# A change to a kernel

A Trainium2 kernel in raw Bass. Each change is traced through the code before it is run; then its result is given, and at the end why.

## The inputs

From the reference program:

~~~python
kernel_name = 'mk_pixart_seq_d4_seqx_r8_9d4382'
~~~

The reference program's inputs, by name, type and shape:

~~~text
x: float32 [16, 56, 128]
cond_1024: float32 [16, 128]
ctx_1024: float32 [16, 1500, 128]
L0_xcond_ln_gamma: float32 [128]
L0_xcond_ln_beta: float32 [128]
L0_xcond_Wq: float32 [128, 128]
L0_xcond_Wk: float32 [128, 128]
L0_xcond_Wv: float32 [128, 128]
L0_xcond_router_W: float32 [384, 3]
L0_xcond_router_b: float32 [3]
L0_xcond_e_w1: float32 [3, 384, 256]
L0_xcond_e_b1: float32 [3, 256]
L0_xcond_e_w2: float32 [3, 256, 128]
L0_xcond_e_b2: float32 [3, 128]
L0_xcond_gate_w1: float32 [384, 128]
L0_xcond_gate_b1: float32 [128]
L0_xcond_gate_w2: float32 [128, 128]
L0_xcond_gate_b2: float32 [128]
L0_xcond_out_w: float32 [128, 128]
L0_xcond_out_b: float32 [128]
L1_xcond_Wq: float32 [128, 128]
L1_xcond_bq: float32 [128]
L1_xcond_Wkv: float32 [128, 256]
L1_xcond_bkv: float32 [256]
L1_xcond_Wp: float32 [128, 128]
L1_xcond_bp: float32 [128]
L1_xcond_Wss_q: float32 [128, 256]
L1_xcond_bss_q: float32 [256]
L1_xcond_Wss_kv: float32 [128, 256]
L1_xcond_bss_kv: float32 [256]
L2_xcond_W_mod: float32 [128, 768]
L2_xcond_b_mod: float32 [768]
L2_xcond_W_qkv: float32 [128, 384]
L2_xcond_b_qkv: float32 [384]
L2_xcond_W_proj: float32 [128, 128]
L2_xcond_b_proj: float32 [128]
L2_xcond_W_qc: float32 [128, 128]
L2_xcond_b_qc: float32 [128]
L2_xcond_W_kvc: float32 [128, 256]
L2_xcond_b_kvc: float32 [256]
L2_xcond_W_cproj: float32 [128, 128]
L2_xcond_b_cproj: float32 [128]
L2_xcond_W_mlp1: float32 [128, 512]
L2_xcond_b_mlp1: float32 [512]
L2_xcond_W_mlp2: float32 [512, 128]
L2_xcond_b_mlp2: float32 [128]
L3_xcond_ln1_g: float32 [128]
L3_xcond_ln1_b: float32 [128]
L3_xcond_aff1_w: float32 [128, 256]
L3_xcond_aff1_b: float32 [256]
L3_xcond_ln2_g: float32 [128]
L3_xcond_ln2_b: float32 [128]
L3_xcond_aff2_w: float32 [128, 256]
L3_xcond_aff2_b: float32 [256]
L3_xcond_sa_qw: float32 [128, 128]
L3_xcond_sa_qb: float32 [128]
L3_xcond_sa_kw: float32 [128, 128]
L3_xcond_sa_kb: float32 [128]
L3_xcond_sa_vw: float32 [128, 128]
L3_xcond_sa_vb: float32 [128]
L3_xcond_sa_ow: float32 [128, 128]
L3_xcond_sa_ob: float32 [128]
L3_xcond_ca_qw: float32 [128, 128]
L3_xcond_ca_qb: float32 [128]
L3_xcond_ca_kw: float32 [128, 128]
L3_xcond_ca_kb: float32 [128]
L3_xcond_ca_vw: float32 [128, 128]
L3_xcond_ca_vb: float32 [128]
L3_xcond_ca_ow: float32 [128, 128]
L3_xcond_ca_ob: float32 [128]
L3_xcond_ffn_w1: float32 [128, 512]
L3_xcond_ffn_b1: float32 [512]
L3_xcond_ffn_w2: float32 [512, 128]
L3_xcond_ffn_b2: float32 [128]
~~~

## The kernel

This version passes the check below. Parts that the changes do not touch are left out, as marked.

~~~python
from collections import namedtuple
from contextlib import ExitStack
import concourse.bass as bass
from concourse import mybir
F32 = mybir.dt.float32
F16 = mybir.dt.float16
ALU = mybir.AluOpType
ACT = mybir.ActivationFunctionType
AX = mybir.AxisListType
B, T, D = 16, 56, 128
S = 1500
C = 12
KC = S // C
NT = 3
TC = C // NT
TK = S // NT
NH, DH = 16, 8
# ... lines 18 to 20 left out
PW = 2 * T
NP = NH // 2
R = B * T
HR = R // 2
RT = R // PW
E = 3
DFF = 4 * D
QUAD = 4
ROWS = 2 + 3 * 2 * DH
VW = 2 * DH + 2
RING = 4
UNITS = NP * NT
SC_RING = 3
MX_BANK, MX_RING = 3, 3
PV_BANK = 6
MISC_BANK = 7
# ... lines 37 to 42 stand in the diff
SLOT_MISC = {0: (True, 8), 1: (False, 0), 2: (False, 1), 3: (False, 2), 4: (False, 3), 6: (False, 4),
             8: (False, 5), 9: (False, 6), 10: (False, 7)}
MAXES = [2, 2, 2, 2, 2, 2, 2, 3, 2, 3, 2, 0]
JOIN_BANK = MX_BANK + 1
CHAIN_MISC = {5: 3, 7: 4}
# ... lines 48 to 52 left out
STACKED = 16 * 2
# ... lines 54 to 79 left out
NORM = [("mean",), ("var",), ("spread",)]
def norm(k):
    return [(kind[0], k) for kind in NORM]
HIDDEN = [("hid", j) for j in range(DFF // D)]
QK = [("q", 0), ("k", 0)]
CHAINS = {
    ("entry", 1): norm(1) + [("cq", 0)],
    ("cross", 1): [("out", 0)] + norm(2) + QK,
    ("self", 2): [("out", 0)] + norm(3) + [("cq", 0)],
    ("cross", 2): [("out", 0)] + norm(4) + HIDDEN + [("ffn", 0)] + norm(5) + QK,
    ("self", 3): [("out", 0), ("cq", 0)],
    ("cross", 3): [("out", 0)] + norm(6) + HIDDEN + [("ffn", 0), ("rows", 0)],
}
MODULATION = {1: (Q_SCALE, Q_SHIFT), 2: (SCALE_A, SHIFT_A), 3: None, 4: (SCALE_M, SHIFT_M), 5: (GAMMA_1, BETA_1),
# ... lines 94 to 102 stand in the diff
    for stage, layer, u in CHAIN_ORDER:
        chain, was = [], None
        for kind, arg in CHAINS[stage, layer]:
            fed = None
            if kind in ("var", "ffn"):
                fed = counted("step_fed_act")
            elif kind in ("spread", "q") or kind == "out" or (kind, arg) == ("hid", 0) or (kind, layer) == ("cq", 1):
# ... lines 110 to 122 stand in the diff
        for n, step in enumerate(chain):
            plan[first + n // 2, CHAIN_SLOTS[n % 2]] = step
# ... lines 125 to 131 stand in the diff
    for b in range(B - 2):
# ... lines 133 to 143 stand in the diff
        def sem(name):
            if name not in sems:
                sems[name] = stack.enter_context(nc.semaphore(name))
            return sems[name]
        def sb(name, shape, dt=F32):
            return stack.enter_context(nc.sbuf_tensor(name, shape, dt))
        PS = stack.enter_context(nc.psum_tensor("PS", [128, 8, 512], F32))
        W = {}
        first_cols = sum(w[name].shape[1] for name in FIRST_WEIGHTS)
        first_w = sb("first_w", [128, first_cols])
        at = 0
        for name in FIRST_WEIGHTS:
            W[name] = first_w[:, at:at + w[name].shape[1]].unsqueeze(1)
            at += w[name].shape[1]
        for name in WEIGHTS:
            if name not in FIRST_WEIGHTS:
                rows, cols = w[name].shape
# ... lines 161 to 163 left out
        place, nv = {}, 0
# ... lines 165 to 174 left out
        std8 = sb("std8", [PW, 2, RT // 2])
        rstd8 = sb("rstd8", [PW, 2, RT // 2])
# ... lines 177 to 190 left out
        eps = sb("eps", [128, 2])
# ... lines 192 to 199 left out
        A = [A_first[:, k, :] for k in range(4)] + [sb(f"A{i}", [128, R]) for i in range(4, 10)]
        CEN, SQ, XH = A[0], A[1], A[3]
        OALL = sb("OALL", [128, R])
# ... lines 203 to 221 left out
        q_all = sb("q_all", [128, QUAD, B, PW], F16)
        q_st = sb("q_st", [128, 2, QUAD, PW], F16)
        q_mx = sb("q_mx", [128, 2, QUAD, PW], F16)
# ... lines 225 to 231 left out
        orec = sb("orec", [128, 2 * T])
# ... lines 233 to 245 left out
        xn_b = A[1][:, 2 * T:6 * T].rearrange("p (a j t) -> p a j t", a=2, j=2)
        v2_b = A[0][0:PW, 0:4 * D].rearrange("p (a s d) -> p a s d", a=2, s=2)
# ... lines 248 to 254 left out
        def ge(eng, name, value=1):
            if not (isinstance(value, int) and value <= 0):
                eng.wait_ge(sem(name), value)
# ... lines 258 to 262 left out
        def ahead(misc, steps, bank):
            for b, k in steps:
                misc((b, 0, b), k, bank)
# ... lines 266 to 273 left out
        def pipeline(first, body):
            def at(b):
                return (b, b // 2, b % 2) if b < B else None
            first()
            for b in range(B):
                body(at(b), at(b + 1), at(b + 2), at(b + 3))
        def ge_ahead(eng, *waits):
            values = [(name, v if isinstance(v, int) else eng.snap(v)) for name, v in waits]
# ... lines 282 to 284 left out
        def ge_known(eng, *waits):
            values = [(name, v if isinstance(v, int) else eng.to_reg(v)) for name, v in waits]
            eng.wait_ge(sem("ident_done"), 1)
            for name, v in values:
                ge(eng, name, v)
        def rows_of(t, b):
            return t[:, bass.ds(b * T, T)]
        def pair(k):
# ... lines 293 to 298 stand in the diff
            return t.rearrange("p (b t) -> p b t", b=HB)
        def hspread(k, u):
            return mod[:, k, HB * u:HB * u + HB].unsqueeze(2).to_broadcast([128, HB, T])
        def by_batch(t):
            return t[:, :].rearrange("p (b t) -> p b t", b=B)
        def spread(k):
            return mod[:, k, :].unsqueeze(2).to_broadcast([128, B, T])
        block = stack.enter_context(nc.Block())
        def cross_of(layer):
            if layer == 1:
                return dict(n=0, norm=0, mod=True, kw=W["L1_xcond_Wkv"][:, 0, 0:D], vw=W["L1_xcond_Wkv"][:, 0, D:2 * D],
# ... lines 310 to 326 left out
        SELF = {
# ... lines 328 to 334 left out
        FFN = {
# ... lines 336 to 339 left out
        LNS = [("x_in", 0), ("x0", 0), ("x1", 1), ("x2_self", 1), ("x2_cross", 1), ("x2", 0), ("x3_cross", 0)]
# ... lines 341 to 348 left out
        def _(sp):
            sp.dma_start(xrows[:, :, :], x.rearrange("b t d -> (b t) d").rearrange("(k p) d -> p k d", p=PW))\
              .then_inc(sem("x_loaded"), 16)
            sp.dma_start(cond_sb[:, :], cond).then_inc(sem("cond_loaded"), 16)
# ... lines 353 to 359 left out
            for layer in range(layers):
                n0 = B * (layer - 1)
                def fetch(dst, b, signal):
                    rows = ctx[bass.ds(b, 1)].rearrange("o (p c) d -> (o p) c d", p=KC)
# ... lines 364 to 421 left out
                def q_stack(u, rows=(0, 1)):
                    lo, hi = HB * u, HB * u + HB
                    sp.wait_ge(sem("q_out"), WRITTEN * (2 * (layer - 1) + u + 1))
                    for a in rows:
                        sp.dma_start(q_all[64 * a + 2:64 * a + ROWS, :, lo:hi, :].rearrange("p k b n -> p k (b n)"),
                                     q_dram[QUAD * a:QUAD * a + QUAD, :, :, lo:hi, :]
                                     .rearrange("k d j b n -> (d j) k (b n)")).then_inc(sem("q_stacked"), 16)
                def q_ready(u):
                    sp.wait_ge(sem("q_stacked"), STACKED * (2 * (layer - 1) + u + 1))
# ... lines 431 to 437 left out
                def q_max(batch):
                    ge(sp, "max_ready", UNITS * (n0 + batch[0] - 1))
                    q_for(batch, q_mx, "q_mx_loaded")
# ... lines 441 to 446 left out
                def first():
                    load((0, 0, 0))
                    load((1, 0, 1))
                    keys_first(0)
                    if layer == 1:
# ... lines 452 to 462 stand in the diff
                    q_max((1, 0, 1))
                def attend(batch, following, behind, third):
                    b, i, p = batch
                    if following:
# ... lines 467 to 471 left out
                    if behind:
                        q_max(behind)
# ... lines 474 to 488 left out
            sp.wait_ge(sem("stored"), 32)
        @block.gpsimd
        def _(pool):
            pool.memset(ident[:, :], 0.0).then_inc(sem("ident_zero"), 1)
            pool.memset(mean_w[:, :], 1.0 / D).then_inc(sem("consts"), 1)
            pool.memset(to_dims[:, :, :], 0.0).then_inc(sem("consts"), 1)
            pool.memset(eps[:, 0:1], 1e-5).then_inc(sem("consts"), 1)
            pool.memset(eps[:, 1:2], 1e-6).then_inc(sem("consts"), 1)
# ... lines 497 to 505 left out
            pool.memset(q_all[:, :, :, :], 0.0).then_inc(sem("consts"), 1)
            pool.wait_ge(sem("consts"), 8)
            def qk_copy(batch):
# ... lines 509 to 511 left out
                pool.tensor_copy(qk_b[:, p, :], rows_of(A[5], b)).then_inc(sem("qk_copied"), 1)
# ... lines 513 to 550 left out
            def cross_copies(layer, rest):
                cr = cross_of(layer)
# ... lines 553 to 590 left out
                def first():
# ... lines 592 to 612 left out
        def _(act):
# ... lines 614 to 616 left out
            def norm_steps(k):
# ... lines 618 to 620 left out
                for u in range(2):
                    act.wait_ge(sem("ln_var"), 2 * k + u + 1)
                    act.activation(std8[:, u, :], PS[0:PW, 4 + u, 0:RT // 2], ACT.Sqrt,
                                   bias=eps[0:PW, LNS[k][1]:LNS[k][1] + 1]).then_inc(sem("ln_std"), 1)
            norm_steps(0)
            act.wait_ge(sem("turned"), 1)
            for u in range(2):
                act.wait_ge(sem("ln_done"), u + 1)
                act.activation(halves(A[4])[:, u, :], halves(XH)[:, u, :], ACT.Identity, scale=col("L0_xcond_ln_gamma"),
                               bias=col("L0_xcond_ln_beta")).then_inc(sem("nx_done"), 1)
# ... lines 631 to 645 left out
            def l0_exp(batch):
                b, i, p, r = batch
                act.wait_ge(sem("neg0_done"), b + 1)
                act.activation(p0[:, p, :].rearrange("q (t k) -> q t k", t=NT), PS[0:T, 3 * p:3 * p + 3, 0:TK], ACT.Exp,
                               bias=neg0[:, p:p + 1], accum_out=sum0[:, p:p + 1]).then_inc(sem("p0_done"), 1)
# ... lines 651 to 671 left out
            def preparation(layer):
                cr = cross_of(layer)
                n0 = B * cr["n"]
                def misc(batch, k, bank=MISC_BANK):
                    b, i, p = batch
                    n = n0 + b
                    kind, t = MISC[k]
                    if kind == "T":
                        act.wait_ge(sem("cxT_ready"), NT * n + t + 1)
                        dst = cxT[:, TK * t:TK * t + TK]
                        if cr["mod"]:
                            if t == 0:
                                act.wait_ge(sem("mod_copied"), b + 1)
                            act.activation(dst, PS[:, bank, 0:TK], ACT.Identity, scale=mod_b[:, p, 0:1],
                                           bias=mod_b[:, p, 1:2]).then_inc(sem("cxT_done"), 1)
                        else:
                            act.activation(dst, PS[:, bank, 0:TK], ACT.Copy).then_inc(sem("cxT_done"), 1)
                    elif kind == "K":
                        act.wait_ge(sem("k_ready"), NT * n + t + 1)
                        ge(act, "k_lo_done", NT * (n - 2) + t + 1)
                        act.activation(k_full[:, p, TK * t:TK * t + TK], PS[:, bank, 0:TK], ACT.Identity, bias=cr["kb"])\
                           .then_inc(sem("k_full_done"), 1)
                    else:
                        act.wait_ge(sem("v_ready"), NT * n + t + 1)
                        act.activation(v_sb[:, p, TC * t:TC * t + TC, :, 0:2 * DH],
                                       PS[0:KC, bank, :].rearrange("p (c r d) -> p c r d", c=TC, r=NP), ACT.Copy)\
                           .then_inc(sem("v_done"), 1)
# ... lines 699 to 705 left out
            for e in range(E):
                act.wait_ge(sem("router_shifted"), e + 1)
                act.activation(A[e][:, :], A[e][:, :], ACT.Exp).then_inc(sem("router_exp"), 1)
            misc1 = preparation(1)
            for k in range(2 * E + 1):
                bias = col("L0_xcond_e_b1", k) if k < 2 * E else col("L0_xcond_gate_b1")
                if layers > 1:
                    ahead(misc1, AHEAD[3 * k:3 * k + 1], DENSE_BANK)
# ... lines 714 to 716 left out
                act.activation(halves(A[7]), pair(1 + k % 2), ACT.Identity, bias=bias).then_inc(sem("hid_z"), 1)
                act.activation(halves(A[8]), pair(1 + k % 2), ACT.Tanh, bias=half[:, k:k + 1], scale=0.5)\
                   .then_inc(sem("hid_tanh"), 1)
                if layers > 1:
                    ahead(misc1, AHEAD[3 * k + 1:3 * k + 3], DENSE_BANK)
            act.wait_ge(sem("gate_ready"), 1)
            act.activation(halves(A[7]), pair(0), ACT.Tanh, bias=half[:, 7:8], scale=0.25).then_inc(sem("gate_tanh"), 1)
# ... lines 724 to 731 stand in the diff
                       .then_inc(sem("step_done_act"), 1)
            def work_on(step):
                if step.kind == "mean":
                    act.wait_ge(sem(step.done[0]), step.done[1])
                    act.activation(sq_h, cen_h, ACT.Square).then_inc(sem("step_fed_act"), 1)
# ... lines 737 to 742 stand in the diff
                ge(act, "q_out", WRITTEN * n)
                ge(act, "dve_consts", DVE_CONSTS)
                act.activation(qh[:, :, h, :], hbatch(cq_h), ACT.Copy, scale=mask[:, h:h + 1]).then_inc(sem("q_high"), 1)
            def cross(layer):
                cr = cross_of(layer)
                n0 = B * cr["n"]
                misc = preparation(layer)
                plan = CROSS_PLAN[layer]
                def shift_rows(batch):
                    b, i, p = batch
                    act.wait_ge(sem(f"q_loaded{p}"), 16 * (B // 2 * cr["n"] + i + 1))
                    act.wait_ge(sem("shift_ready"), n0 + b + 1)
                    act.activation(q_st[64:66, p, :, :], PS[64:66, MX_BANK, 0:QUAD * PW].rearrange("p (k n) -> p k n", k=QUAD),
                                   ACT.Copy).then_inc(sem("shift_done1"), 1)
                def attend(batch, following, behind, _):
                    b, i, p = batch
                    for c in range(C):
# ... lines 760 to 766 left out
                        for u in range(2):
                            act.wait_ge(sem("scores_ready"), 2 * n + u + 1)
                            act.activation(probs[:, c % RING, u * HR:(u + 1) * HR],
                                           PS[0:KC, (2 * c + u) % SC_RING, 0:HR], ACT.Exp).then_inc(sem("exp_done"), 1)
# ... lines 771 to 779 left out
            def self_attention(layer):
                s = SELF[layer][0]
                misc = preparation(layer)
                def exponentials(batch):
# ... lines 784 to 786 left out
                    act.activation(s_sh[p], s_sh[p], ACT.Exp).then_inc(sem("ss_exp"), 1)
                def back(batch):
                    b, i, p = batch
                    n = B * s + b
                    act.wait_ge(sem("spT_ready"), n + 1)
                    ge(act, "spv_ready", n)
# ... lines 793 to 801 stand in the diff
                def both(b, n):
# ... lines 803 to 809 stand in the diff
                    beside(b, 2)
# ... lines 811 to 819 stand in the diff
                cross(1)
            if layers > 2:
                self_attention(2)
                cross(2)
            if layers > 3:
                self_attention(3)
                cross(3)
                whole("cross", 3, 1)
        @block.tensor
        def _(pe):
            mm = pe.matmul
            def linear(dst, weights, rows, signal):
                for u in range(2):
                    for k, (wt, r) in enumerate(zip(weights, rows)):
# ... lines 834 to 842 left out
            def norm_steps(k):
# ... lines 844 to 846 left out
                for u in range(2):
                    mm(pair(0)[:, u, :], mean_w[:, :], halves(X)[:, u, :], start=True, stop=True).then_inc(sem("ln_mean"), 1)
# ... lines 849 to 867 left out
            pe.transpose(PS[:, 7, 0:D], W["L0_xcond_Wk"][:, 0, :], ident[:, :]).then_inc(sem("wkT_ready"), 1)
# ... lines 869 to 943 left out
            def preparation(layer):
                cr = cross_of(layer)
                n0 = B * cr["n"]
                def misc(batch, k, bank=MISC_BANK, behind_step=None):
                    b, i, p = batch
                    n = n0 + b
                    kind, t = MISC[k]
                    if behind_step:
                        pe.wait_ge(sem(behind_step.done[0]), behind_step.done[1])
                    if k == 0:
                        ge(pe, "v_done", NT * n)
                    else:
                        was, wt = MISC[k - 1]
                        if was == "K":
                            pe.wait_ge(sem("k_full_done"), NT * n + wt + 1)
                        else:
                            ge(pe, {"T": "cxT_done", "V": "v_done"}[was], NT * n + wt + 1)
                    if kind == "T":
                        if t == 0:
                            if cr["norm"] is None:
                                pe.wait_ge(sem(f"cx_loaded{p}"), LOADED * (B // 2 * cr["n"] + i + 1))
                            else:
                                pe.wait_ge(sem("cx_normed"), n + 1)
                        for c in range(TC):
                            last = pe.transpose(PS[:, bank, c * KC:(c + 1) * KC], cx[:, p, TC * t + c, :],
                                                ident[0:KC, 0:KC])
                        last.then_inc(sem("cxT_ready"), 1)
                    elif kind == "K":
                        pe.wait_ge(sem("cxT_done"), NT * n + t + 1)
                        mm(PS[:, bank, 0:TK], cr["kw"], cxT[:, TK * t:TK * t + TK], start=True, stop=True)\
                            .then_inc(sem("k_ready"), 1)
                    else:
                        pe.wait_ge(sem("cxT_done"), NT * n + t + 1)
                        for c in range(TC):
                            k0 = (TC * t + c) * KC
                            last = mm(PS[0:KC, bank, c * D:(c + 1) * D], cxT[:, k0:k0 + KC], cr["vw"],
                                      start=True, stop=True)
                        last.then_inc(sem("v_ready"), 1)
# ... lines 982 to 993 left out
            for k in range(2 * E + 1):
# ... lines 995 to 1001 left out
                if k < 2 * E:
                    wts = [w1[:, k // 2, j, (k % 2) * D:(k % 2 + 1) * D] for j in range(3)]
                else:
                    wts = [W["L0_xcond_gate_w1"][:, j, :] for j in range(3)]
# ... lines 1006 to 1023 left out
            def evacuated(layer, batch, k):
                kind, t = MISC[k]
                return {"T": "cxT_done", "K": "k_full_done", "V": "v_done"}[kind], NT * (B * (layer - 1) + batch[0]) + t + 1
            def multiply(step, bank):
                kind, layer, u = step.kind, step.layer, step.u
                f = FFN.get(layer)
                dst = PS[:, bank, 0:HR]
                chain = STEPS[step.stage, layer, u]
                k = chain.index(step)
                if k:
                    pe.wait_ge(sem(chain[k - 1].done[0]), chain[k - 1].done[1])
                if step.fed:
                    pe.wait_ge(sem(step.fed[0]), step.fed[1])
                if step.stage == "entry" and kind == "mean":
                    ge(pe, "x0")
                if kind == "out":
                    wt = cross_of(layer)["ow"] if step.stage == "cross" else SELF[layer][3]
                    last = mm(dst, wt, hcols(A[5], u), start=True, stop=True)
                elif kind == "mean":
                    last = mm(dst, mean_w[:, :], hcols(X, u), start=True, stop=True)
                elif kind == "var":
                    for j in range(RT // 2):
                        last = mm(PS[0:PW, bank, j:j + 1], sq_h[:, j * PW:(j + 1) * PW], mean_w[:, 0:1], start=True, stop=True)
                elif kind == "spread":
                    for j in range(RT // 2):
                        last = mm(PS[:, bank, j * PW:(j + 1) * PW], rstd8[:, u, j:j + 1].to_broadcast([PW, 128]),
                                  ident[0:PW, 0:PW], start=True, stop=True)
                elif kind == "hid":
                    last = mm(dst, W[f[0]][:, 0, step.arg * D:(step.arg + 1) * D], hcols(A[4], u), start=True, stop=True)
                elif kind == "ffn":
                    for j in range(4):
                        last = mm(dst, W[f[2]][:, j, :], hid_h[j], start=(j == 0), stop=(j == 3))
                elif kind == "q":
                    last = mm(dst, SELF[layer + 1][1][0], hcols(A[4], u), start=True, stop=True)
                elif kind == "k":
                    last = mm(dst, SELF[layer + 1][1][1], hcols(A[4], u), start=True, stop=True)
                elif kind == "cq":
                    last = mm(dst, CROSS_Q[layer][0], cq_input(layer, u), start=True, stop=True)
                else:
                    for j in range(RT // 2):
                        last = pe.transpose(PS[0:PW, bank, j * D:(j + 1) * D],
                                            X[:, u * HR + j * PW:u * HR + (j + 1) * PW], ident[:, :])
                last.then_inc(sem("step_ready"), 1)
            def cross(layer):
                cr = cross_of(layer)
                n0 = B * cr["n"]
                plan = CROSS_PLAN[layer]
                if layer > 1:
                    pe.wait_ge(sem("so_out"), B * (layer - 1))
# ... lines 1073 to 1077 left out
                misc = preparation(layer)
                def unit(batch, u, joined=None):
                    b, i, p = batch
                    n = n0 + b
                    if joined is not None and u == 1:
# ... lines 1083 to 1095 stand in the diff
                    b, i, p = batch
                    pe.wait_ge(sem("split_done"), n0 + b + 1)
                    pe.wait_ge(sem("max_done"), UNITS * (n0 + b + 1))
                    for r in range(NP):
                        a, k = r // QUAD, r % QUAD
                        last = mm(PS[64 * a:64 * a + 2, MX_BANK, k * PW:k * PW + PW], msplit[:, r, :],
# ... lines 1102 to 1126 left out
                def scores(batch, c):
                    b, i, p = batch
                    n = C * (n0 + b) + c
                    if c == 0:
                        pe.wait_ge(sem(f"q_loaded{p}"), 16 * (B // 2 * cr["n"] + i + 1))
# ... lines 1132 to 1141 left out
                def first():
# ... lines 1143 to 1145 left out
                def beside(batch, c, behind):
                    step = plan.get((batch[0], c))
                    if step:
                        before = CHAIN_MISC[c]
# ... lines 1150 to 1177 left out
                pipeline(first, attend)
            def self_attention(layer):
                s, wts, _, ow, _ = SELF[layer]
                misc = preparation(layer)
                def turn(batch):
                    b, i, p = batch
                    if b == 0:
                        pe.wait_ge(sem("attn_out"), PAIRS * (layer - 1))
                    ge_ahead(pe, ("ss_exp", B * s + b + 1))
                    for rb in range(NP):
                        last = pe.transpose(PS[0:PW, 4, rb * T:(rb + 1) * T],
                                            s_sh[p][:, 2 * rb:2 * rb + 2, :].rearrange("p h t -> p (h t)"), ident[0:T, 0:T])
                    last.then_inc(sem("spT_ready"), 1)
                def front(batch, before=None):
                    b, i, p = batch
# ... lines 1193 to 1199 stand in the diff
                        if u and before:
                            turn(before)
                            ge(pe, "so_out", n - 1)
                        last = mm(PS[0:T, 2 * p + u, 0:HR], q_b[:, p, :],
                                  km_b[:, p, NP * u:NP * u + NP, :].rearrange("p h t -> p (h t)"), start=True, stop=True)
                    last.then_inc(sem("ss_ready"), 1)
                def values(batch):
                    b, i, p = batch
                    ge_ahead(pe, ("spT_done", B * s + b + 1))
                    for k in range(2):
# ... lines 1210 to 1228 stand in the diff
                    values(b)
                    beside(b, 1)
                    beside(b, 2)
                def back(b):
                    turn(b)
                    ge(pe, "so_out", B * s + b[0])
                    values(b)
# ... lines 1236 to 1242 stand in the diff
            if layers > 2:
                self_attention(2)
                cross(2)
            if layers > 3:
                self_attention(3)
                cross(3)
                pe.wait_ge(sem("attn_out"), 3 * PAIRS)
                whole("cross", 3, 1)
        @block.vector
        def _(dve):
            chain = [0]
            def then(instruction):
                chain[0] += 1
                instruction.then_inc(sem("dve_chain"), 1)
                dve.wait_ge(sem("dve_chain"), chain[0])
            dve.wait_ge(sem("xT_ready"), 1)
            dve.tensor_copy(halves(X), pair(0)).then_inc(sem("x_in"), 1)
            def norm_steps(k):
# ... lines 1261 to 1264 left out
                for u in range(2):
                    dve.wait_ge(sem("ln_std"), 2 * k + u + 1)
                    dve.reciprocal(rstd8[:, u, :], std8[:, u, :]).then_inc(sem("ln_rstd"), 1)
# ... lines 1268 to 1277 left out
            dve.tensor_copy(wkT[:, :], PS[:, 7, 0:D]).then_inc(sem("turned"), 1)
            def modulate(dst, scale, shift, signal, k):
                dve.wait_ge(sem("ln_done"), 2 * (k + 1))
                then(dve.tensor_tensor(by_batch(dst), by_batch(XH), spread(scale), ALU.mult))
                dve.tensor_tensor(by_batch(dst), by_batch(dst), spread(shift), ALU.add).then_inc(sem(signal), 1)
# ... lines 1283 to 1286 left out
            dve.tensor_scalar(siluT[:, :], siluT[:, :], 0.5, None, ALU.mult).then_inc(sem("silu_done"), 1)
# ... lines 1288 to 1414 left out
            for k in range(2 * E + 1):
# ... lines 1416 to 1419 left out
                dve.scalar_tensor_tensor(out=(OALL, A[3])[k % 2][:, :], in0=A[8][:, :], scalar=1.0, in1=A[7][:, :],
                                         op0=ALU.add, op1=ALU.mult).then_inc(sem("hid_done"), 1)
                if k == 1:
                    router_probs()
                if k >= 2 and k % 2 == 0:
# ... lines 1425 to 1428 left out
                    if e == 0:
                        dve.tensor_tensor(A[6][:, :], A[6][:, :], A[0][:, :], ALU.mult).then_inc(sem("expert_done"), 1)
                    else:
                        then(dve.tensor_tensor(A[9][:, :], A[9][:, :], A[e][:, :], ALU.mult))
                        dve.tensor_tensor(A[6][:, :], A[6][:, :], A[9][:, :], ALU.add).then_inc(sem("expert_done"), 1)
# ... lines 1434 to 1439 left out
            dve.scalar_tensor_tensor(out=X[:, :], in0=A[8][:, :], scalar=0.5, in1=X[:, :],
                                     op0=ALU.mult, op1=ALU.add).then_inc(sem("x0"), 1)
            dve.wait_ge(sem("x0"), 1)
            def feed(step):
                layer, u = step.layer, step.u
                if step.stage == "cross":
                    dve.wait_ge(sem("attn_out"), PAIRS * (layer - 1) + PAIRS // 2 * (u + 1))
                    bias = cross_of(layer)["vb"]
                else:
                    dve.wait_ge(sem("so_out"), B * (layer - 2) + HB * (u + 1))
                    bias = SELF[layer][2][2]
                dve.tensor_scalar(hcols(A[5], u), hcols(OALL, u), bias, None, ALU.add).then_inc(sem("step_fed"), 1)
            def evacuate(step, bank):
                kind, layer, u = step.kind, step.layer, step.u
                src, xs = PS[:, bank, 0:HR], hcols(X, u)
# ... lines 1455 to 1462 stand in the diff
                    if kind == "out":
                        bias = cross_of(layer)["ob"] if step.stage == "cross" else SELF[layer][4]
                    else:
                        bias = col(FFN[layer][3])
                    gate = {("self", "out"): GATE_A, ("cross", "ffn"): GATE_M}.get((step.stage, kind)) if layer == 2 else None
                    if gate is None:
                        dve.scalar_tensor_tensor(out=xs, in0=src, scalar=bias, in1=xs, op0=ALU.add, op1=ALU.add)\
                           .then_inc(sem("step_done"), 1)
                    else:
                        dve.tensor_scalar(xh_h, src, bias, None, ALU.add).then_inc(sem("step_done"), 1)
                        dve.wait_ge(sem("step_done"), step.done[1])
                        then(dve.tensor_tensor(hbatch(xh_h), hbatch(xh_h), hspread(gate, u), ALU.mult))
                        dve.tensor_tensor(xs, xs, xh_h, ALU.add).then_inc(sem("step_fed"), 1)
                elif kind == "mean":
                    dve.tensor_tensor(cen_h, xs, src, ALU.subtract).then_inc(sem("step_done"), 1)
                elif kind == "spread":
                    dve.tensor_tensor(xh_h, cen_h, src, ALU.mult).then_inc(sem("step_done"), 1)
                    if MODULATION[step.arg]:
                        scale, shift = MODULATION[step.arg]
                        dst = hbatch(hcols(A[4], u))
                        dve.wait_ge(sem("step_done"), step.done[1])
                        then(dve.tensor_tensor(dst, hbatch(xh_h), hspread(scale, u), ALU.mult))
                        dve.tensor_tensor(dst, dst, hspread(shift, u), ALU.add).then_inc(sem("step_fed"), 1)
                elif kind == "q":
                    dve.tensor_scalar(hcols(A[5], u), src, SELF[layer + 1][2][0], QSCALE, ALU.add, ALU.mult)\
                       .then_inc(sem("step_done"), 1)
                elif kind == "k":
                    dve.tensor_scalar(hcols(A[6], u), src, SELF[layer + 1][2][1], None, ALU.add).then_inc(sem("step_done"), 1)
                elif kind == "cq":
                    dve.tensor_scalar(cq_h, src, CROSS_Q[layer][1], QSCALE, ALU.add, ALU.mult).then_inc(sem("step_done"), 1)
                else:
                    dve.tensor_copy(out_rows[u], PS[0:PW, bank, :].rearrange("p (k d) -> p k d", d=D))\
                       .then_inc(sem("step_done"), 1)
# ... lines 1496 to 1503 left out
            def cross(layer):
                cr = cross_of(layer)
                n0 = B * cr["n"]
                plan = CROSS_PLAN[layer]
# ... lines 1508 to 1529 left out
                def finish(batch):
# ... lines 1531 to 1537 left out
                    dve.scalar_tensor_tensor(out=acc[:, :, p, :], in0=pv[:, :, 1, :], scalar=head_mask[:, 1:2],
                                             in1=acc[:, :, p, :], op0=ALU.mult, op1=ALU.add).then_inc(sem("attn_read"), 1)
                def divide(i):
                    n = PAIRS * cr["n"] + i
                    dve.wait_ge(sem("pair_ready"), n + 1)
                    dve.reciprocal(orec[:, :], PS[:, JOIN_BANK, PW:2 * PW]).then_inc(sem("orec_done"), 1)
# ... lines 1544 to 1546 left out
                def first():
# ... lines 1548 to 1578 left out
                        divide(PAIRS - 1)
                pipeline(first, attend)
            def self_attention(layer):
                s, _, bs, _, ob = SELF[layer]
                def front(batch):
# ... lines 1584 to 1590 stand in the diff
                    ge(dve, "ss_shifted", n)
                    mx_u = s_mx[:, :].rearrange("p (u h) -> p u h", u=2)
                    dve.tensor_reduce(mx_u, sc, AX.X, ALU.max).then_inc(sem("ss_max"), 1)
                    ge(dve, "spT_ready", n - 1)
                    dve.wait_ge(sem("ss_max"), n + 1)
                    dve.tensor_tensor(s_sh[p].rearrange("p (u h) t -> p u h t", u=2), sc,
                                      mx_u.unsqueeze(3).to_broadcast([T, 2, NP, T]), ALU.subtract)\
                       .then_inc(sem("ss_shifted"), 1)
                def back(batch):
# ... lines 1600 to 1621 stand in the diff
                batches(front, both, back)
            def whole(stage, layer, u):
# ... lines 1624 to 1630 stand in the diff
                cross(1)
            if layers > 2:
                self_attention(2)
                cross(2)
            if layers > 3:
                self_attention(3)
                cross(3)
                whole("cross", 3, 1)
# ... lines 1639 to 1653 left out
~~~

## The check

Each version is built for the chip and then run in the instruction-level simulator with its race detector on. The run must end, and the outputs must be finite and agree with the reference within bounds. A version can fail by a data race, a semaphore race, a deadlock, NaN or inf, wrong values, a read of memory that it has not written, or a refusal by the build. The simulator fills memory that was never written with NaN and refuses most reads of bytes that still belong to an earlier tile.

## Change 1, to the kernel above

~~~diff
--- before.py
+++ after.py
@@ -37,6 +37,7 @@
 MISC = [("T", 0), ("T", 1), ("T", 2), ("K", 0), ("K", 1), ("K", 2), ("V", 0), ("V", 1), ("V", 2)]
 AHEAD = [(0, k) for k in range(9)] + [(1, k) for k in range(8)]
 DENSE_BANK, SELF_BANK = 0, 5
+CHAIN_BANK, SV_BANK, SELF_PV = 7, 6, D
 CX_ROWS = ((0, 112), (112, KC))
 LOADED = 16 * len(CX_ROWS)
 HB = B // 2
@@ -94,9 +95,9 @@
               6: (GAMMA_2, BETA_2)}
 CHAIN_ORDER = [("entry", 1, 0), ("entry", 1, 1), ("cross", 1, 0), ("cross", 1, 1), ("self", 2, 0), ("self", 2, 1),
                ("cross", 2, 0), ("cross", 2, 1), ("self", 3, 0), ("self", 3, 1), ("cross", 3, 0), ("cross", 3, 1)]
-Step = namedtuple("Step", "stage layer u kind arg ready done fed")
+Step = namedtuple("Step", "stage layer u kind arg ready done fed root")
 def chain_steps():
-    steps, count = {}, dict(step_ready=0, step_done=0, step_done_act=0, step_fed=0, step_fed_act=0)
+    steps, count = {}, dict(step_ready=0, step_done=0, step_done_act=0, step_fed=0, step_fed_act=0, step_root=0)
     def counted(name):
         count[name] += 1
         return name, count[name]
@@ -110,13 +111,15 @@
                 fed = counted("step_fed")
             elif kind == "mean" and ((was == "out" and stage == "self") or (was == "ffn" and layer == 2)):
                 fed = counted("step_fed")
-            done = counted("step_done_act" if kind in ("var", "hid") else "step_done")
-            chain.append(Step(stage, layer, u, kind, arg, counted("step_ready"), done, fed))
+            done = counted("step_done_act" if kind == "hid" else "step_done")
+            root = [counted("step_root")[1] for _ in range(2)] if kind == "var" else None
+            chain.append(Step(stage, layer, u, kind, arg, counted("step_ready"), done, fed, root))
             was = kind
         steps[stage, layer, u] = chain
     return steps
 STEPS = chain_steps()
 CHAIN_SLOTS = (5, 7)
+EXP_LN = "natural_log_exp_and_others"
 def cross_plan(layer):
     plan = {}
     for chain, first in ((STEPS["entry" if layer == 1 else "self", layer, 1], 1), (STEPS["cross", layer, 0], HB + 1)):
@@ -125,7 +128,7 @@
     return plan
 def self_plan(layer):
     plan = {}
-    for chain, first in ((STEPS["cross", layer - 1, 1], 0), (STEPS["self", layer, 0], HB + 1)):
+    for chain, first in ((STEPS["cross", layer - 1, 1], 0), (STEPS["self", layer, 0], HB)):
         for n, step in enumerate(chain):
             plan[first + n // 2, 2 * (n % 2)] = step
     free = []
@@ -133,11 +136,11 @@
         due = -(-len(AHEAD) * (b + 1) // (B - 2))
         free += [(b, place) for place in (1, 0, 2) if (b, place) not in plan][:due - len(free)]
     plan.update(zip(sorted(free), AHEAD))
-    order = sorted(plan)
-    return {at: (plan[at], plan[order[n - 1]] if n else None) for n, at in enumerate(order)}
+    return plan
 CROSS_PLAN = {layer: cross_plan(layer) for layer in (1, 2, 3)}
 SELF_PLAN = {layer: self_plan(layer) for layer in (2, 3)}
 SPLIT_BATCH = 4
+SPLIT_SELF = {layer: HB + len(CHAINS["self", layer]) // 2 for layer in (2, 3)}
 def build(nc, x, cond, ctx, w, out, layers=4):
     with ExitStack() as stack:
         sems = {}
@@ -293,6 +296,9 @@
             return PS[:, 2 * k:2 * k + 2, 0:HR]
         def halves(t):
             return t.rearrange("p (u r) -> p u r", u=2) if isinstance(t, bass.AP) else t[:, :].rearrange("p (u r) -> p u r", u=2)
+        def mx_loads(layer, batch):
+            b, i, p = batch
+            return 16 * ((HB - 1 + p) * (layer - 1) + i + p)
         def hcols(t, u):
             return t[:, u * HR:(u + 1) * HR]
         def hbatch(t):
@@ -452,11 +458,10 @@
                         keys_first(1)
                     for p in range(2):
                         ge(sp, f"q_loaded{p}", 16 * HB * (layer - 1))
-                        ge(sp, f"q_mx_loaded{p}", 16 * HB * (layer - 1))
+                        ge(sp, f"q_mx_loaded{p}", 16 * (HB - 1 + p) * (layer - 1))
                     q_out(0)
                     q_stack(0)
                     q_ready(0)
-                    q_max((0, 0, 0))
                     q_scores((0, 0, 0))
                     if layer > 1:
                         keys_first(1)
@@ -724,8 +729,10 @@
             def evacuate(step, bank):
                 if step.kind == "var":
                     act.wait_ge(sem(step.ready[0]), step.ready[1])
-                    act.activation(std8[:, step.u, :], PS[0:PW, bank, 0:RT // 2], ACT.Sqrt,
-                                   bias=eps[0:PW, LNS[step.arg][1]:LNS[step.arg][1] + 1]).then_inc(sem("step_done_act"), 1)
+                    act.activation(std8[:, 0, :], PS[0:PW, bank, 0:RT // 2], ACT.Ln,
+                                   bias=eps[0:PW, LNS[step.arg][1]:LNS[step.arg][1] + 1]).then_inc(sem("step_root"), 1)
+                    act.wait_ge(sem("step_root"), step.root[0])
+                    act.activation(std8[:, 1, :], std8[:, 0, :], ACT.Exp, scale=-0.5).then_inc(sem("step_root"), 1)
                 elif step.kind == "hid":
                     act.wait_ge(sem(step.ready[0]), step.ready[1])
                     act.activation(hid_h[step.arg], PS[:, bank, 0:HR], ACT.Identity, bias=col(FFN[step.layer][1], step.arg))\
@@ -737,6 +744,7 @@
                 elif (step.kind, step.arg) == HIDDEN[-1]:
                     act.wait_ge(sem(step.done[0]), step.done[1])
                     act.activation(hidden, hidden, FFN[step.layer][4]).then_inc(sem("step_fed_act"), 1)
+                    act.preload_act_table_set(EXP_LN)
             def q_high(layer, u, h):
                 n = 2 * (layer - 1) + u
                 ge(act, *STEPS["entry" if layer == 1 else "self", layer, u][-1].done)
@@ -793,9 +801,9 @@
                     act.activation(pT_b, PS[0:PW, 4, 0:NP * T], ACT.Copy).then_inc(sem("spT_done"), 1)
                 def beside(b, place):
                     if (b[0], place) in SELF_PLAN[layer]:
-                        item, _ = SELF_PLAN[layer][b[0], place]
+                        item = SELF_PLAN[layer][b[0], place]
                         if isinstance(item, Step):
-                            evacuate(item, SELF_BANK)
+                            evacuate(item, CHAIN_BANK)
                             work_on(item)
                         else:
                             ahead(misc, [item], SELF_BANK)
@@ -803,7 +811,7 @@
                     back(b)
                     beside(b, 0)
                     exponentials(n)
-                    if b[0] == B - 4:
+                    if b[0] == SPLIT_SELF[layer]:
                         q_high(layer, 0, 0)
                         q_high(layer, 0, 1)
                     beside(b, 1)
@@ -811,9 +819,10 @@
                 batches(exponentials, both, back)
             def whole(stage, layer, u):
                 for step in STEPS[stage, layer, u]:
-                    evacuate(step, SELF_BANK)
+                    evacuate(step, CHAIN_BANK)
                     work_on(step)
             if layers > 1:
+                act.preload_act_table_set(EXP_LN)
                 whole("entry", 1, 0)
                 q_high(1, 0, 0)
                 q_high(1, 0, 1)
@@ -1083,13 +1092,17 @@
                         pe.wait_ge(sem("attn_out"), PAIRS * cr["n"] + joined)
                     t, a, k = u // NP, u % 2, u % NP // 2
                     if u == 0:
-                        pe.wait_ge(sem(f"q_mx_loaded{p}"), 16 * (B // 2 * cr["n"] + i + 1))
+                        if b:
+                            pe.wait_ge(sem(f"q_mx_loaded{p}"), mx_loads(layer, batch))
+                        else:
+                            pe.wait_ge(sem("q_stacked"), STACKED * (2 * (layer - 1) + 1))
                         ge(pe, "shift_done", n)
                         ge(pe, "shift_done1", n)
                     if u % NP == 0:
                         pe.wait_ge(sem(f"k_stacked{t}"), STACKED * (n + 1))
                     ge(pe, "max_done", UNITS * n + u + 1 - MX_RING)
-                    mm(PS[0:PW, MX_BANK + u % MX_RING, 0:TK], q_mx[64 * a:64 * a + ROWS, p, k, :],
+                    rows = slice(64 * a, 64 * a + ROWS)
+                    mm(PS[0:PW, MX_BANK + u % MX_RING, 0:TK], q_mx[rows, p, k, :] if b else q_all[rows, k, 0, :],
                        k_st[64 * a:64 * a + ROWS, p, k, TK * t:TK * t + TK], start=True, stop=True)\
                         .then_inc(sem("max_ready"), 1)
                 def shift(batch):
@@ -1193,7 +1206,7 @@
                     n = B * s + b
                     pe.wait_ge(sem("self_copied"), 3 * (n + 1))
                     ge(pe, "sv_done", n)
-                    mm(PS[0:PW, 6, 0:D], xn_b[:, p, :, :].rearrange("p j t -> p (j t)"), wts[2], start=True, stop=True)\
+                    mm(PS[0:PW, SV_BANK, 0:D], xn_b[:, p, :, :].rearrange("p j t -> p (j t)"), wts[2], start=True, stop=True)\
                         .then_inc(sem("sv_ready"), 1)
                     ge(pe, "ss_shifted", n - 1)
                     for u in range(2):
@@ -1210,19 +1223,17 @@
                         for h in range(2):
                             for g in range(NG):
                                 wt = (v2_b[:, p, h, :], pair_mask[:, h, :])[k]
-                                last = mm(PS[32 * g:32 * g + 32, 7, k * T:(k + 1) * T], wt[:, 32 * g:32 * g + 32],
+                                last = mm(PS[32 * g:32 * g + 32, SV_BANK, SELF_PV + k * T:SELF_PV + (k + 1) * T], wt[:, 32 * g:32 * g + 32],
                                           pT_b[:, (2 * g + h) * T:(2 * g + h + 1) * T], start=(h == 0), stop=(h == 1),
                                           skip_group_check=True)
                     last.then_inc(sem("spv_ready"), 1)
                 def beside(b, place):
                     if (b[0], place) in SELF_PLAN[layer]:
-                        item, was = SELF_PLAN[layer][b[0], place]
+                        item = SELF_PLAN[layer][b[0], place]
                         if isinstance(item, Step):
-                            if was is not None and not isinstance(was, Step):
-                                ge(pe, *evacuated(layer, (was[0], 0, was[0]), was[1]))
-                            multiply(item, SELF_BANK)
+                            multiply(item, CHAIN_BANK)
                         else:
-                            misc((item[0], 0, item[0]), item[1], SELF_BANK, was if isinstance(was, Step) else None)
+                            ahead(misc, [item], SELF_BANK)
                 def both(b, n):
                     front(n, b)
                     beside(b, 0)
@@ -1236,7 +1247,7 @@
                 batches(front, both, back)
             def whole(stage, layer, u):
                 for step in STEPS[stage, layer, u]:
-                    multiply(step, SELF_BANK)
+                    multiply(step, CHAIN_BANK)
             if layers > 1:
                 whole("entry", 1, 0)
                 cross(1)
@@ -1455,8 +1466,15 @@
                 if kind == "hid":
                     return
                 if kind == "var":
-                    dve.wait_ge(sem(step.done[0]), step.done[1])
-                    dve.reciprocal(rstd8[:, u, :], std8[:, u, :]).then_inc(sem("step_fed"), 1)
+                    root, half_vr = std8[:, 1, :], rstd8[:, 1 - u, :]
+                    dve.wait_ge(sem("step_root"), step.root[1])
+                    dve.scalar_tensor_tensor(out=half_vr, in0=PS[0:PW, bank, 0:RT // 2],
+                                             scalar=eps[0:PW, LNS[step.arg][1]:LNS[step.arg][1] + 1], in1=root,
+                                             op0=ALU.add, op1=ALU.mult).then_inc(sem("step_done"), 1)
+                    dve.wait_ge(sem("step_done"), step.done[1])
+                    then(dve.scalar_tensor_tensor(out=half_vr, in0=half_vr, scalar=-0.5, in1=root, op0=ALU.mult, op1=ALU.mult))
+                    dve.scalar_tensor_tensor(out=rstd8[:, u, :], in0=half_vr, scalar=1.5, in1=root,
+                                             op0=ALU.add, op1=ALU.mult).then_inc(sem("step_fed"), 1)
                     return
                 dve.wait_ge(sem(step.ready[0]), step.ready[1])
                 if kind in ("out", "ffn"):
@@ -1584,7 +1602,7 @@
                     b, i, p = batch
                     n = B * s + b
                     dve.wait_ge(sem("sv_ready"), n + 1)
-                    dve.tensor_tensor(v2_b[:, p, :, :], PS[0:PW, 6, 0:D].unsqueeze(1).to_broadcast([PW, 2, D]),
+                    dve.tensor_tensor(v2_b[:, p, :, :], PS[0:PW, SV_BANK, 0:D].unsqueeze(1).to_broadcast([PW, 2, D]),
                                       pair_mask[:, :, :], ALU.mult).then_inc(sem("sv_done"), 1)
                     dve.wait_ge(sem("ss_ready"), n + 1)
                     sc = PS[0:T, 2 * p:2 * p + 2, 0:HR].rearrange("p u (h t) -> p u h t", h=NP)
@@ -1600,22 +1618,22 @@
                     b, i, p = batch
                     n = B * s + b
                     dve.wait_ge(sem("spv_ready"), n + 1)
-                    dve.reciprocal(orec[:, 0:T], PS[:, 7, T:2 * T]).then_inc(sem("so_rec"), 1)
+                    dve.reciprocal(orec[:, 0:T], PS[:, SV_BANK, SELF_PV + T:SELF_PV + 2 * T]).then_inc(sem("so_rec"), 1)
                     dve.wait_ge(sem("so_rec"), n + 1)
-                    dve.tensor_tensor(rows_of(OALL, b), PS[:, 7, 0:T], orec[:, 0:T], ALU.mult).then_inc(sem("so_out"), 1)
+                    dve.tensor_tensor(rows_of(OALL, b), PS[:, SV_BANK, SELF_PV:SELF_PV + T], orec[:, 0:T], ALU.mult).then_inc(sem("so_out"), 1)
                 def beside(b, place):
                     if (b[0], place) in SELF_PLAN[layer]:
-                        item, _ = SELF_PLAN[layer][b[0], place]
+                        item = SELF_PLAN[layer][b[0], place]
                         if isinstance(item, Step):
-                            evacuate(item, SELF_BANK)
+                            evacuate(item, CHAIN_BANK)
                 def both(b, n):
-                    item, _ = SELF_PLAN[layer].get((b[0], 0), (None, None))
+                    item = SELF_PLAN[layer].get((b[0], 0))
                     if isinstance(item, Step) and item.kind == "out":
                         feed(item)
                     front(n)
                     beside(b, 0)
                     back(b)
-                    if b[0] == B - 4:
+                    if b[0] == SPLIT_SELF[layer]:
                         q_low(layer, 0)
                     beside(b, 1)
                     beside(b, 2)
@@ -1624,7 +1642,7 @@
                 for step in STEPS[stage, layer, u]:
                     if step.kind == "out":
                         feed(step)
-                    evacuate(step, SELF_BANK)
+                    evacuate(step, CHAIN_BANK)
             if layers > 1:
                 whole("entry", 1, 0)
                 q_low(1, 0)
~~~

### Trace

1. Hunks in order.
- Constants: `CHAIN_BANK`=7, `SV_BANK`=6, `SELF_PV`=128.
- `Step` gains `root`; new counter `step_root`; "var" now counts `done` on `step_done`.
- `EXP_LN` names a table set.
- `self_plan`: the "self" chain starts at batch `HB`=8 instead of 9; the predecessor `was` is dropped.
- `SPLIT_SELF` = 8 + len//2: 10 for layer 2 (5 steps), 9 for layer 3 (2 steps).
- `mx_loads`, the SP wait on `q_mx_loaded{p}`, removal of `q_max((0, 0, 0))`.
- ACT "var": Ln into `std8[:, 0, :]`, Exp into `std8[:, 1, :]`; two `preload_act_table_set` calls.
- ACT, PE, DVE `beside`/`whole`: chain steps move from bank 5 to bank 7; `q_high`/`q_low` move to `SPLIT_SELF`.
- PE `unit`: batch 0 reads `q_all` behind `q_stacked`.
- PE `values`, DVE `back`: output moves from bank 7 to bank 6, columns 128..240.
- DVE "var": a Newton step through `rstd8[:, 1 - u, :]`.

2. `q_mx_loaded` counts. Slot 0 now loads for b=2,4,..,14 (7 loads a layer), slot 1 for b=1,..,15 (8). `mx_loads`: layer 1, b=1: 16·(0+0+1)=16; b=2: 16·1=16; b=14: 16·7=112; b=15: 16·8=128. Layer 2, b=2: 16·(7+1)=128; b=1: 16·(8+1)=144. The SP wait in layer 2 is 112 for p=0 and 128 for p=1. All agree. Can the next load of a slot overlap a wait? `q_max` for b waits `max_ready` ≥ 24·(n0+b−1), meaning all units of b−2 are complete. For b=2 that is batch 0, harmless.

3. `q_all[rows, k, 0, :]`: fp16, 50 partitions from 0 or 64, 112 contiguous columns, the same shape as the `q_mx` operand. Writers: the Pool memset for rows 0,1 and 64,65, and `q_stack(0)` for rows 2..49 and 66..113, batches 0..7. The wait is `q_stacked` ≥ 32·(2(layer−1)+1): 32, 96, 160, the value of `q_ready(0)`. Could `q_stack(1)` increments fill it? SP passes `q_ready(0)` at that same value before anything later is issued. The memset is ordered before the DMAs into the same tensor only through left-out lines. The next layer's `q_stack(0)` sits behind `q_out`, a whole layer later.

4. "var" counters. In `chain_steps` var takes one `step_done` and two `step_root`; the following "spread" takes `step_fed`. DVE increments `step_done` once (first instruction) and `step_fed` once (last); ACT increments `step_root` twice and no longer `step_done_act`. Counts match. Every read-after-write is guarded: Exp waits `step.root[0]`, DVE waits `step.root[1]`, then `step.done[1]`, then `then(...)`. PE's "spread" waits `chain[k - 1].done`, which now covers the last read of the bank (Ln earlier, then DVE), and `step.fed`.

5. Values. r = exp(−0.5·ln(v+eps)). `half_vr` = (v+eps)·r, then (·−0.5)·r, then (·+1.5)·r = r(1.5 − 0.5(v+eps)r²), the Newton step for 1/sqrt. The operands are one PSUM tensor, an SBUF pointer scalar and an SBUF tensor, all from partition 0, which is legal. Scratch reuse: `rstd8[:, 1 - u, :]` was last read on PE by an earlier "spread" matmul, whose DVE evacuation (waiting for that matmul) precedes this instruction in DVE order. The next Ln overwrites `std8` after a "mean" evacuation on DVE that follows this block, so the order holds by chain. Whether `preload_act_table_set` accepts this call is not shown by the printed lines; the Trainium skill does list that set name as holding exp and ln.

6. Plan for layer 2. Chain ("cross",1): out, mean, var, spread, q, k at (0,0),(0,2),(1,0),(1,2),(2,0),(2,2). Chain ("self",2,0): out (8,0), mean (8,2), var (9,0), spread (9,2), cq (10,0). `feed` at b=8 waits `so_out` ≥ 8, given by `back(7)` in the previous trip: no cycle. `q_high` at b=10 follows `beside(10, 0)` on ACT and waits for cq's done; DVE evacuates it in `beside(b, 0)` before `q_low`. Layer 3: out (8,0), cq (8,2), split at 9. Both close. Layer 2's cross chain has 15 steps, batches 0..7, ending before 8.

7. Removed waits between steps and misc items. Steps now own bank 7, misc owns bank 5. Misc to misc is ordered by `MISC[k - 1]` waits and `v_done`. In self-attention the first step of a chain has k=0 and waits only on `step.fed`; `feed` is on DVE after the previous chain's last DVE evacuation, without a printed wait on it, as before the change for consecutive steps. First use of bank 7 in self-attention at (0,0): the last misc of cross on bank 7 precedes the last `attn_out`; the waits are partly left out.

8. Bank 6 now carries two streams: the V projection (columns 0..128, PE writes in `front`, DVE reads) and the attention output (columns 128..240, PE writes in `values`, DVE reads in `back`). The Trainium skill, "PSUM — Partial Sum Buffer", states that two engines on one bank and quadrant collide even at disjoint columns. Accumulation itself is safe: each g has its own quadrant, the k groups run one after the other, and the sv matmul lies outside them.

9. Pair A: does `values(b)` overlap DVE's read of sv(b+1)? `values(b)` waits `spT_done` ≥ Bs+b+1, that is ACT's copy after `turn(b)`. DVE's sv read in `front(b+1)` signals `sv_done`, and PE waits `sv_done` ≥ n only at the next front, which for n=b+1 covers the read of sv(b). `ge(pe, "so_out", n - 1)` covers `back(b−1)`, which DVE issues before `front(b+1)`. A step at (b,0) may give an order through `feed` or `done`, but those precede `front(n)` on DVE. No printed wait orders the read of sv(b+1) before `values(b)`.

10. Pair B: does the sv matmul overlap DVE's `back`? PE `both(b, b+1)` opens with `front(b+1)`: waits `self_copied` and `sv_done` ≥ b+1 (DVE `front(b)`), then writes `PS[0:PW, SV_BANK, 0:D]`. DVE's `back(b−1)` comes after `front(b)` in its stream and reads bank 6, columns 128..240. The wait `so_out` ≥ n−1 stands after the sv matmul. Trip b=3, layer 2: the plan gives free slots to misc only, so PE runs `values(3)`, misc items that wait on ACT counters, then `front(5)`'s sv matmul with `sv_done` ≥ 5, while DVE has just been released by `spv_ready` ≥ 4 to read bank 6 twice. The remaining possible order is `self_copied`; Pool's waits for those copies are left out. The printed lines leave the PE write and the DVE read of bank 6, partitions 0..111, unordered. Before the change these two sat in banks 6 and 7.

11. Weighing. Counters and values close on printed lines, and so does the new `q_all` read but for the memset; no deadlock cycle appears. Two unordered PE-write/DVE-read pairs on bank 6 arise in every self-attention trip, pair A already at b=0 of layer 2. The bytes are disjoint, so the fault is a bank conflict rather than wrong data in the simulator; a pass needs left-out waits to close both pairs or byte-level tracking only. A build refusal of the preload call would come earlier but rests on unseen behaviour. The forecast is a data race on PSUM bank 6.

Verdict before the run: it fails with a data race (chance of passing: 36 in 100).

### Result

The version failed with a data race.

~~~text
PsumBankConflict: PSUM bank conflict (core 0): PE WRITE(PS) and the earlier DVE READ(PS) both use PSUM bank 6, partitions 0-31, and nothing orders them: the earlier instruction is DVE instruction #1092 and engine PE is only synchronized with DVE instructions through #1091.
Prior Instruction I-28389 : DVE TensorTensor wait:S[sv_ready]>=2 out=[dt.float32@A_first_set+256:[[3584, 112], [1, 256]]] in=[dt.float32@PS_set+3072:[[4096, 112], [0, 2], [1, 128]], dt.float32@pair_mask_set:[[256, 112], [1, 256]]] op=AluOpType.mult  update:S[sv_done]++1
Current Instruction I-14710 :  PE Matmult wait:S[spT_done]>=1 out=[dt.float32@PS_set+3200:[[4096, 32], [1, 56]]] in=[dt.float32@A9_set:[[896, 112], [1, 56]], dt.float32@A_first_set:[[3584, 112], [1, 32]]] start_tensor_calc=True stop_tensor_calc=False tile_size=(128, 32) tile_position=(0, 0) 
~~~

## Trying a fix

Step 9 found this: `sv_ready` ≥ 2 marks DVE's read of batch 1's V projection, #1092, and `spT_done` ≥ 1 marks `values` of batch 0. PE needs `sv_done` for the following batch before `values`. Step 10's pair needs `so_out` before the sv matmul; shared bank 6 stays.

~~~diff
--- before.py
+++ after.py
@@ -1207,4 +1207,5 @@
                     pe.wait_ge(sem("self_copied"), 3 * (n + 1))
                     ge(pe, "sv_done", n)
+                    ge(pe, "so_out", n - 1)
                     mm(PS[0:PW, SV_BANK, 0:D], xn_b[:, p, :, :].rearrange("p j t -> p (j t)"), wts[2], start=True, stop=True)\
                         .then_inc(sem("sv_ready"), 1)
@@ -1213,5 +1214,4 @@
                         if u and before:
                             turn(before)
-                            ge(pe, "so_out", n - 1)
                         last = mm(PS[0:T, 2 * p + u, 0:HR], q_b[:, p, :],
                                   km_b[:, p, NP * u:NP * u + NP, :].rearrange("p h t -> p (h t)"), start=True, stop=True)
@@ -1238,4 +1238,5 @@
                     front(n, b)
                     beside(b, 0)
+                    pe.wait_ge(sem("sv_done"), B * s + n[0] + 1)
                     values(b)
                     beside(b, 1)
~~~

`values(b)` now follows DVE's read of sv(b+1), and the sv matmul of b+1 follows `back(b-1)`. The final `back` already waits on `so_out` ≥ B·s+15, behind the last sv read in DVE order. DVE signals `sv_done` before it waits for `ss_ready`, and `back(b-1)` needs only earlier PE work, so no cycle appears. The remaining risk is a later fault of bank 7 or the moved splits, partly on left-out lines. Chance of passing: 82 in 100.

The patched version passed the check.

The run confirms that the two `sv_done` and `so_out` waits together are enough for the check; the patched version was not run on a chip. The patch cures the reported fault by a real order and keeps the shared bank. The `so_out` wait now stands earlier in PE's stream, so the first scores matmul and `turn(before)`, which do not write bank 6, also stay behind `back(b-1)`. No run had the `sv_done` wait without the `so_out` hunk, so the need for that hunk rests on the left-out `self_copied` waits.

## Why change 1 failed

The rule comes from the Trainium skill, "PSUM — Partial Sum Buffer": two engines on one bank and quadrant at the same time collide even at disjoint columns. Before the change `values` wrote bank 7 and the V projection bank 6, so neither pair needed an order. On a chip, an overlap raises `PSUM_COLLISION` and the reader mostly gets wrong data (not run).

The trace in hindsight. Step 9 decided it: pair A is the reported pair, and step 11 placed it at b=0 of layer 2. Pair B was not reported; the patched version orders it by the `so_out` wait ahead of the sv matmul. Step 10's order of `back(b−1)` after `front(b)` on DVE holds, and so does step 9's order of `back(b−1)` before `front(b+1)`. Step 6 has a false count: `CHAINS["cross", 2]` has 1+3+4+1+3+2 = 14 steps, not 15, so in `self_plan(3)` it takes batches 0..6, not 0..7; "ending before 8" still holds. Step 11's "in every self-attention trip" is too wide for pair B, since at b=0 there is no `back(b−1)`. The run reaching layer 2 settles the preload doubt of step 5. Steps 3, 7 and 10 rested on left-out waits.

To carry over. When a change brings two streams into one PSUM bank, list every access by one engine (TensorE, VectorE or ScalarE) against every access by another in the same bank and quadrant, reads against reads included. Find an order for each pair, by a wait or by a chain of waits and engine order. Disjoint columns give no protection.
